# Folding the layer-0 bias term of the second CIN layer into the leftover pair products, and removing the separate row-sum path

A Trainium2 kernel in raw Bass, reviewed for correctness before it was run.

## The reference

~~~python
import numpy as np
import jax
import jax.numpy as jnp
def _softmax(x, axis=-1):
    return jax.nn.softmax(x, axis=axis)
def _gelu(x):
    return jax.nn.gelu(x, approximate=True)
def _silu(x):
    return jax.nn.silu(x)
def _sigmoid(x):
    return jax.nn.sigmoid(x)
def _layernorm(x, axis=-1, eps=1e-05):
    m = jnp.mean(x, axis=axis, keepdims=True)
    v = jnp.var(x, axis=axis, keepdims=True)
    return (x - m) / jnp.sqrt(v + eps)
def _scatter_add(tgt, idx, src, axis=0):
    return tgt.at[idx].add(src)
def _segment_sum(src, seg, n):
    return jax.ops.segment_sum(src, seg, n)
kernel_name = 'mk_dlrm_tower_d1_rec_r8_039e06'
def setup_inputs(seed: int=0):
    np.random.seed(seed)
    _w = jnp.asarray
    def _rec_inputs():
        import jax
        import jax.numpy as jnp
        _tk = jax.random.key(seed)
        dense_ctx = jax.random.normal(jax.random.fold_in(_tk, 190), (512, 16), jnp.float32)
        ids = jnp.stack([jax.random.randint(jax.random.fold_in(_tk, 200 + f), (512,), 0, v, jnp.int32) for f, v in enumerate([125000, 1000, 1250, 125000, 12500, 1000, 1000, 1250, 12500, 1250, 1250, 125000, 1250, 1250, 1000, 1250, 12500, 1000, 1000, 1250, 1000, 12500, 1250, 12500, 12500, 1250, 1250, 1000, 12500, 1250, 1250, 1000])], axis=1)
        tbl_0 = 0.05 * jax.random.normal(jax.random.fold_in(_tk, 500 + 0), (125000, 64), jnp.float32)
        tbl_1 = 0.05 * jax.random.normal(jax.random.fold_in(_tk, 500 + 1), (1000, 64), jnp.float32)
        tbl_2 = 0.05 * jax.random.normal(jax.random.fold_in(_tk, 500 + 2), (1250, 64), jnp.float32)
        tbl_3 = 0.05 * jax.random.normal(jax.random.fold_in(_tk, 500 + 3), (125000, 64), jnp.float32)
        tbl_4 = 0.05 * jax.random.normal(jax.random.fold_in(_tk, 500 + 4), (12500, 64), jnp.float32)
        tbl_5 = 0.05 * jax.random.normal(jax.random.fold_in(_tk, 500 + 5), (1000, 64), jnp.float32)
        tbl_6 = 0.05 * jax.random.normal(jax.random.fold_in(_tk, 500 + 6), (1000, 64), jnp.float32)
        tbl_7 = 0.05 * jax.random.normal(jax.random.fold_in(_tk, 500 + 7), (1250, 64), jnp.float32)
        tbl_8 = 0.05 * jax.random.normal(jax.random.fold_in(_tk, 500 + 8), (12500, 64), jnp.float32)
        tbl_9 = 0.05 * jax.random.normal(jax.random.fold_in(_tk, 500 + 9), (1250, 64), jnp.float32)
        tbl_10 = 0.05 * jax.random.normal(jax.random.fold_in(_tk, 500 + 10), (1250, 64), jnp.float32)
        tbl_11 = 0.05 * jax.random.normal(jax.random.fold_in(_tk, 500 + 11), (125000, 64), jnp.float32)
        tbl_12 = 0.05 * jax.random.normal(jax.random.fold_in(_tk, 500 + 12), (1250, 64), jnp.float32)
        tbl_13 = 0.05 * jax.random.normal(jax.random.fold_in(_tk, 500 + 13), (1250, 64), jnp.float32)
        tbl_14 = 0.05 * jax.random.normal(jax.random.fold_in(_tk, 500 + 14), (1000, 64), jnp.float32)
        tbl_15 = 0.05 * jax.random.normal(jax.random.fold_in(_tk, 500 + 15), (1250, 64), jnp.float32)
        tbl_16 = 0.05 * jax.random.normal(jax.random.fold_in(_tk, 500 + 16), (12500, 64), jnp.float32)
        tbl_17 = 0.05 * jax.random.normal(jax.random.fold_in(_tk, 500 + 17), (1000, 64), jnp.float32)
        tbl_18 = 0.05 * jax.random.normal(jax.random.fold_in(_tk, 500 + 18), (1000, 64), jnp.float32)
        tbl_19 = 0.05 * jax.random.normal(jax.random.fold_in(_tk, 500 + 19), (1250, 64), jnp.float32)
        tbl_20 = 0.05 * jax.random.normal(jax.random.fold_in(_tk, 500 + 20), (1000, 64), jnp.float32)
        tbl_21 = 0.05 * jax.random.normal(jax.random.fold_in(_tk, 500 + 21), (12500, 64), jnp.float32)
        tbl_22 = 0.05 * jax.random.normal(jax.random.fold_in(_tk, 500 + 22), (1250, 64), jnp.float32)
        tbl_23 = 0.05 * jax.random.normal(jax.random.fold_in(_tk, 500 + 23), (12500, 64), jnp.float32)
        tbl_24 = 0.05 * jax.random.normal(jax.random.fold_in(_tk, 500 + 24), (12500, 64), jnp.float32)
        tbl_25 = 0.05 * jax.random.normal(jax.random.fold_in(_tk, 500 + 25), (1250, 64), jnp.float32)
        tbl_26 = 0.05 * jax.random.normal(jax.random.fold_in(_tk, 500 + 26), (1250, 64), jnp.float32)
        tbl_27 = 0.05 * jax.random.normal(jax.random.fold_in(_tk, 500 + 27), (1000, 64), jnp.float32)
        tbl_28 = 0.05 * jax.random.normal(jax.random.fold_in(_tk, 500 + 28), (12500, 64), jnp.float32)
        tbl_29 = 0.05 * jax.random.normal(jax.random.fold_in(_tk, 500 + 29), (1250, 64), jnp.float32)
        tbl_30 = 0.05 * jax.random.normal(jax.random.fold_in(_tk, 500 + 30), (1250, 64), jnp.float32)
        tbl_31 = 0.05 * jax.random.normal(jax.random.fold_in(_tk, 500 + 31), (1000, 64), jnp.float32)
        _rk = jax.random.fold_in(_tk, 7)
        W_top1 = 0.0606339 * jax.random.normal(jax.random.fold_in(_tk, 801), (272, 512), jnp.float32)
        W_top2 = 0.0441942 * jax.random.normal(jax.random.fold_in(_tk, 802), (512, 256), jnp.float32)
        W_top3 = 0.0625 * jax.random.normal(jax.random.fold_in(_tk, 803), (256, 1), jnp.float32)
        b_top1 = jnp.zeros((512,), jnp.float32)
        b_top2 = jnp.zeros((256,), jnp.float32)
        return (dense_ctx, ids, tbl_0, tbl_1, tbl_2, tbl_3, tbl_4, tbl_5, tbl_6, tbl_7, tbl_8, tbl_9, tbl_10, tbl_11, tbl_12, tbl_13, tbl_14, tbl_15, tbl_16, tbl_17, tbl_18, tbl_19, tbl_20, tbl_21, tbl_22, tbl_23, tbl_24, tbl_25, tbl_26, tbl_27, tbl_28, tbl_29, tbl_30, tbl_31, W_top1, b_top1, W_top2, b_top2, W_top3)
    dense_ctx, ids, tbl_0, tbl_1, tbl_2, tbl_3, tbl_4, tbl_5, tbl_6, tbl_7, tbl_8, tbl_9, tbl_10, tbl_11, tbl_12, tbl_13, tbl_14, tbl_15, tbl_16, tbl_17, tbl_18, tbl_19, tbl_20, tbl_21, tbl_22, tbl_23, tbl_24, tbl_25, tbl_26, tbl_27, tbl_28, tbl_29, tbl_30, tbl_31, W_top1, b_top1, W_top2, b_top2, W_top3 = _rec_inputs()
    def _L0_rec_setup():
        import jax, jax.numpy as jnp
        import numpy as np
        NUM_COLS = 32
        EMBED_DIM = 64
        LAYER_DIMS = [128, 128]
        BATCH = 1024
        def _cin_layer(X, prev_x, W, b):
            bsz, m, d = X.shape
            h = prev_x.shape[1]
            x_i = jnp.einsum('bmd,bhd->bmhd', X, prev_x).reshape(bsz, m * h, d)
            x_i = jnp.einsum('oc,bcd->bod', W, x_i) + b[None, :, None]
            return x_i
        key = jax.random.key(seed)
        k_x, k_w0, k_w1 = jax.random.split(key, 3)
        X = jax.random.normal(k_x, (BATCH, NUM_COLS, EMBED_DIM), dtype=jnp.float32)
        in0 = NUM_COLS * NUM_COLS
        in1 = NUM_COLS * LAYER_DIMS[0]
        W0 = jax.random.normal(k_w0, (LAYER_DIMS[0], in0), dtype=jnp.float32) * (1.0 / np.sqrt(in0))
        b0 = jnp.zeros((LAYER_DIMS[0],), dtype=jnp.float32)
        W1 = jax.random.normal(k_w1, (LAYER_DIMS[1], in1), dtype=jnp.float32) * (1.0 / np.sqrt(in1))
        b1 = jnp.zeros((LAYER_DIMS[1],), dtype=jnp.float32)
        return {'X': X, 'W0': W0, 'b0': b0, 'W1': W1, 'b1': b1}
    _L0_rec_all = _L0_rec_setup()
    _L0_rec_in = {k: v for k, v in _L0_rec_all.items() if k in ('W0', 'b0', 'W1', 'b1')}
    del _L0_rec_all
    return {'dense_ctx': dense_ctx, 'ids': ids, 'tbl_0': tbl_0, 'tbl_1': tbl_1, 'tbl_2': tbl_2, 'tbl_3': tbl_3, 'tbl_4': tbl_4, 'tbl_5': tbl_5, 'tbl_6': tbl_6, 'tbl_7': tbl_7, 'tbl_8': tbl_8, 'tbl_9': tbl_9, 'tbl_10': tbl_10, 'tbl_11': tbl_11, 'tbl_12': tbl_12, 'tbl_13': tbl_13, 'tbl_14': tbl_14, 'tbl_15': tbl_15, 'tbl_16': tbl_16, 'tbl_17': tbl_17, 'tbl_18': tbl_18, 'tbl_19': tbl_19, 'tbl_20': tbl_20, 'tbl_21': tbl_21, 'tbl_22': tbl_22, 'tbl_23': tbl_23, 'tbl_24': tbl_24, 'tbl_25': tbl_25, 'tbl_26': tbl_26, 'tbl_27': tbl_27, 'tbl_28': tbl_28, 'tbl_29': tbl_29, 'tbl_30': tbl_30, 'tbl_31': tbl_31, 'W_top1': W_top1, 'b_top1': b_top1, 'W_top2': W_top2, 'b_top2': b_top2, 'W_top3': W_top3, 'L0_rec_W0': _L0_rec_in['W0'], 'L0_rec_b0': _L0_rec_in['b0'], 'L0_rec_W1': _L0_rec_in['W1'], 'L0_rec_b1': _L0_rec_in['b1']}
def reference(dense_ctx, ids, tbl_0, tbl_1, tbl_2, tbl_3, tbl_4, tbl_5, tbl_6, tbl_7, tbl_8, tbl_9, tbl_10, tbl_11, tbl_12, tbl_13, tbl_14, tbl_15, tbl_16, tbl_17, tbl_18, tbl_19, tbl_20, tbl_21, tbl_22, tbl_23, tbl_24, tbl_25, tbl_26, tbl_27, tbl_28, tbl_29, tbl_30, tbl_31, W_top1, b_top1, W_top2, b_top2, W_top3, L0_rec_W0, L0_rec_b0, L0_rec_W1, L0_rec_b1):
    import jax
    import jax.numpy as jnp
    def _L0_rec_ref(X, W0, b0, W1, b1):
        import jax, jax.numpy as jnp
        import numpy as np
        NUM_COLS = 32
        EMBED_DIM = 64
        LAYER_DIMS = [128, 128]
        BATCH = 1024
        def _cin_layer(X, prev_x, W, b):
            bsz, m, d = X.shape
            h = prev_x.shape[1]
            x_i = jnp.einsum('bmd,bhd->bmhd', X, prev_x).reshape(bsz, m * h, d)
            x_i = jnp.einsum('oc,bcd->bod', W, x_i) + b[None, :, None]
            return x_i
        prev_x = X
        cin_outs = []
        for W, b in ((W0, b0), (W1, b1)):
            x_i = _cin_layer(X, prev_x, W, b)
            cin_outs.append(x_i.sum(axis=2))
            prev_x = x_i
        return jnp.concatenate(cin_outs, axis=1)
    e = jnp.stack([tbl_0[ids[:, 0]], tbl_1[ids[:, 1]], tbl_2[ids[:, 2]], tbl_3[ids[:, 3]], tbl_4[ids[:, 4]], tbl_5[ids[:, 5]], tbl_6[ids[:, 6]], tbl_7[ids[:, 7]], tbl_8[ids[:, 8]], tbl_9[ids[:, 9]], tbl_10[ids[:, 10]], tbl_11[ids[:, 11]], tbl_12[ids[:, 12]], tbl_13[ids[:, 13]], tbl_14[ids[:, 14]], tbl_15[ids[:, 15]], tbl_16[ids[:, 16]], tbl_17[ids[:, 17]], tbl_18[ids[:, 18]], tbl_19[ids[:, 19]], tbl_20[ids[:, 20]], tbl_21[ids[:, 21]], tbl_22[ids[:, 22]], tbl_23[ids[:, 23]], tbl_24[ids[:, 24]], tbl_25[ids[:, 25]], tbl_26[ids[:, 26]], tbl_27[ids[:, 27]], tbl_28[ids[:, 28]], tbl_29[ids[:, 29]], tbl_30[ids[:, 30]], tbl_31[ids[:, 31]]], axis=1)
    z = _L0_rec_ref(e, L0_rec_W0, L0_rec_b0, L0_rec_W1, L0_rec_b1)
    z = z.reshape(z.shape[0], -1)
    h = jnp.concatenate([z, dense_ctx], axis=1)
    h = jnp.maximum(h @ W_top1 + b_top1, 0.0)
    h = jnp.maximum(h @ W_top2 + b_top2, 0.0)
    y = h @ W_top3
    return y
_drawn_inputs = setup_inputs
def setup_inputs(seed=0):
    import zlib
    import numpy as np
    out = dict(_drawn_inputs(seed))
    spreads = {'b_top1': (0.0, 0.507),
     'b_top2': (0.0, 0.559),
     'L0_rec_b0': (0.0, 0.1),
     'L0_rec_b1': (0.0, 0.1)}
    factors = {'tbl_0': 8.0,
     'tbl_1': 8.0,
     'tbl_2': 8.0,
     'tbl_3': 8.0,
     'tbl_4': 8.0,
     'tbl_5': 8.0,
     'tbl_6': 8.0,
     'tbl_7': 8.0,
     'tbl_8': 8.0,
     'tbl_9': 8.0,
     'tbl_10': 8.0,
     'tbl_11': 8.0,
     'tbl_12': 8.0,
     'tbl_13': 8.0,
     'tbl_14': 8.0,
     'tbl_15': 8.0,
     'tbl_16': 8.0,
     'tbl_17': 8.0,
     'tbl_18': 8.0,
     'tbl_19': 8.0,
     'tbl_20': 8.0,
     'tbl_21': 8.0,
     'tbl_22': 8.0,
     'tbl_23': 8.0,
     'tbl_24': 8.0,
     'tbl_25': 8.0,
     'tbl_26': 8.0,
     'tbl_27': 8.0,
     'tbl_28': 8.0,
     'tbl_29': 8.0,
     'tbl_30': 8.0,
     'tbl_31': 8.0,
     'L0_rec_W0': 8.0,
     'L0_rec_W1': 5.523,
     'dense_ctx': 3.219}
    for name, (base, spread) in spreads.items():
        noise = np.random.default_rng([zlib.crc32(name.encode()), seed]).standard_normal(out[name].shape)
        drawn = base * np.exp(spread * noise) if base else spread * noise
        out[name] = jnp.asarray(drawn.astype(out[name].dtype))
    for name, factor in factors.items():
        out[name] = (out[name] * factor).astype(out[name].dtype)
    return out
~~~

## The kernel before

This version passed the check below.

~~~python
from contextlib import ExitStack
import numpy as np
import concourse.bass as bass
from concourse import mybir
B, F, DE, H = 512, 32, 64, 128
P = 128
NC = B // P
HF = F // 2
NS = HF // 2
NN = 2 * (NS * HF + NS)
NX = HF * HF
BP = P // 2
KB = 4
NK = BP // KB
CL = 2 * P
CX = CL + F
NP = CX + F
XW = HF + NS
PPS = 3
F1, F2 = 512, 256
DC = 16
NQ = 4
NG = 8
XK = 7
NDT = F // 2 + 2
def bank_uses():
    pair, seven = [("x", 0, g) for g in range(NG)], []
    for c in range(NC):
        for k in range(NK):
            d = [("d", 0, n) for n in range(3 * k, 3 * k + 3)] if c == 0 and 3 * k < NDT else []
            pair += d[:1]
            if k:
                pair.append(("t", c, k - 1))
                seven.append(("t2", c, k - 1))
            pair += d[1:]
            if k == 2:
                seven.append(("s", c, 0))
            if c < NC - 1 and XK <= k < XK + NG:
                pair.append(("x", c + 1, k - XK))
        pair.append(("t", c, NK - 1))
        seven.append(("t2", c, NK - 1))
        if c:
            seven.append(("z0", c - 1, 0))
    seven.append(("z0", NC - 1, 0))
    return pair, {u: n for n, u in enumerate(seven)}
def build(nc, ids, tables, near_a, near_b, cross_a, cross_b, w1t, w0z, b0, b1, ctxt, wt1, bt1, wt2, bt2, wt3, out):
    f32, i32 = mybir.dt.float32, mybir.dt.int32
    ALU, ACT = mybir.AluOpType, mybir.ActivationFunctionType
    AX = mybir.AxisListType
    with ExitStack() as ctx:
        def sb(name, shape, dt=f32):
            return ctx.enter_context(nc.sbuf_tensor(name, shape, dt))
        def sem(name):
            return ctx.enter_context(nc.semaphore(name))
        xt_n, t_n, t2_n = BP * 2 * XW, 2 * F * P, 2 * F * F
        T_AT = 2 * xt_n
        T2_AT = T_AT + 2 * t_n
        MAIN_N = T2_AT + 2 * t2_n
        F_AT, W1_AT = T_AT + t_n, T2_AT
        D_AT = F_AT - F * NN
        assert F_AT + F * NX <= T2_AT and W1_AT + F * H <= MAIN_N and D_AT >= xt_n
        main = sb("main", [P, MAIN_N])
        XT = main[:, 0:T_AT].rearrange("p (c b m) -> p c b m", c=2, m=2 * XW)
        T = main[:, T_AT:T2_AT].rearrange("p (c t n b) -> p c t n b", c=2, t=2, b=BP)
        T2 = main[:, T2_AT:MAIN_N].rearrange("p (c m b) -> p c m b", c=2, b=BP)
        FX = main[:, F_AT:F_AT + F * NX].rearrange("p (m n) -> p m n", m=F)
        D = main[:, D_AT:F_AT].rearrange("p (m n) -> p m n", m=F)
        W1T = main[:, W1_AT:W1_AT + F * H].rearrange("p (m o) -> p m o", m=F)
        H2 = main[:, 0:2 * B].rearrange("p (k b) -> p k b", k=2)
        wt = T_AT + t_n
        WT1 = main[:, wt:wt + 2 * F1].rearrange("p (k n) -> p k n", k=2)
        WT1C = main[0:DC, wt + 2 * F1:wt + 3 * F1]
        WT2 = main[:, wt + 3 * F1:wt + 3 * F1 + 4 * F2].rearrange("p (k n) -> p k n", k=4)
        def in_main(at, dims):
            return bass.AP(main[:, 0:1].tensor, at, [[MAIN_N, P]] + dims)
        PP = sb("PP", [P, PPS, KB, NP])
        U = sb("U", [P, 2, 2 * CL])
        U2 = sb("U2", [P, 2, 2 * 2 * F])
        DT = sb("DT", [P, F, 2, H])
        DLT = sb("DLT", [P, 8, H])
        GL = sb("GL", [P, 2, 8, BP])
        GG = sb("GG", [P, 2, 8, BP])
        W0Z = sb("W0Z", [P, 8, H])
        ZT = sb("ZT", [P, 2, B])
        XG = sb("XG", [P, F + 1, DE])
        H1 = XG[:, 0:F, :].rearrange("p f d -> p (f d)").rearrange("p (k b) -> p k b", k=4)
        DL = GL[:, :, :, :].rearrange("p a m b -> p (a m b)").rearrange("p (m q r) -> p m q r", m=8, q=4)
        gg = GG[:, :, :, :].rearrange("p a m b -> p (a m b)")
        NEAR, NEAR_B = gg[:, 0:NN], gg[:, NN:2 * NN]
        zt = ZT[:, :, :].rearrange("p z b -> p (z b)")
        CROSS, CROSS_B = zt[:, 0:NX], zt[:, NX:2 * NX]
        CTX = sb("CTX", [DC, B])
        Y = U[0:1, 0, :]
        ident = sb("ident", [P, P])
        idx = sb("idx", [P, NC, F], i32)
        S = sb("S", [P, F])
        ST = sb("ST", [F, P])
        LS = sb("LS", [P, F])
        LT = sb("LT", [F, H])
        b0s, b1s = sb("b0s", [P, 1]), sb("b1s", [P, 1])
        b64 = sb("b64", [P, 2])
        bt1s, bt2s, wt3s = sb("bt1s", [P, 4]), sb("bt2s", [P, 2]), sb("wt3s", [P, 2])
        psum = ctx.enter_context(nc.psum_tensor("psum", [P, 8, 512], f32))
        bank = [psum[:, i, :] for i in range(8)]
        ids_in, cross_in, near_in, small_in = sem("ids_in"), sem("cross_in"), sem("near_in"), sem("small_in")
        w1_in = [sem(f"w1_in{i}") for i in range(4)]
        w0z_in, mlp_in = sem("w0z_in"), sem("mlp_in")
        id_zero, id_done = sem("id_zero"), sem("id_done")
        gathered = [sem(f"gathered{i}") for i in range(NQ)]
        zeroed = sem("zeroed")
        cross_sum, near_sum, b_sum = sem("cross_sum"), sem("near_sum"), sem("b_sum")
        v_mm, v_ev = sem("v_mm"), sem("v_ev")
        moved, left = sem("moved"), sem("left")
        dt_mm = sem("dt_mm")
        pair_act, pair_dve = sem("pair_act"), sem("pair_dve")
        lin_mm, lin_ev = sem("lin_mm"), sem("lin_ev")
        x_mm, st_mm, st_ev = sem("x_mm"), sem("st_mm"), sem("st_ev")
        b7_ev = sem("b7_ev")
        xt_full, s_red = sem("xt_full"), sem("s_red")
        pp_ready = sem("pp_ready")
        t_mm, u_ev = sem("t_mm"), sem("u_ev")
        tr_mm = sem("tr_mm")
        g_in = sem("g_in")
        z1_mm, z1_ev, z0_mm, z0_ev = sem("z1_mm"), sem("z1_ev"), sem("z0_mm"), sem("z0_ev")
        h1_mm, h1_ev, h2_mm, h2_ev = sem("h1_mm"), sem("h1_ev"), sem("h2_mm"), sem("h2_ev")
        y_mm, y_ev, out_done = sem("y_mm"), sem("y_ev"), sem("out_done")
        pair_uses, use7 = bank_uses()
        pair_bank, pair_out, counts = {}, {}, {pair_act: 0, pair_dve: 0}
        for i, use in enumerate(pair_uses):
            by = pair_dve if use[0] == "d" and use[2] % 3 != 1 else pair_act
            counts[by] += 1
            pair_bank[use] = 4 + i % 2
            pair_out[use] = by, counts[by]
        pair_before = dict(zip(pair_uses[2:], pair_uses))
        def coefficient_slot(n):
            if n < F // 2:
                return DT[:, 2 * n:2 * n + 2, :, :].rearrange("p a b o -> p (a b o)")
            n -= F // 2
            return DLT[:, 4 * n:4 * n + 4, :].rearrange("p a o -> p (a o)")
        block = ctx.enter_context(nc.Block())
        @block.sync
        def _(sp):
            sp.dma_start(idx[:, :, :], ids).then_inc(ids_in, 16)
            sp.dma_start(CROSS, cross_a).then_inc(cross_in, 16)
            sp.dma_start(CROSS_B, cross_b).then_inc(cross_in, 16)
            for i in range(4):
                sp.dma_start(W1T[:, 8 * i:8 * i + 8, :], w1t[:, 8 * i:8 * i + 8, :]).then_inc(w1_in[i], 16)
            sp.dma_start(W0Z[:, :, :], w0z).then_inc(w0z_in, 16)
            for c in range(NC):
                sp.wait_ge(b7_ev, use7["t2", c, NK - 1] + 1)
                if c:
                    sp.wait_ge(z0_mm, c)
                else:
                    sp.wait_ge(dt_mm, NDT)
                for q in range(4):
                    for h in range(2):
                        for dst, r in ((GL, 0), (GG, F)):
                            sp.dma_start(
                                dst[32 * q:32 * q + 32, h, :, :],
                                T2[64 * h + r:64 * h + r + F, c % 2, 8 * q:8 * q + 8, :],
                            ).then_inc(g_in, 16)
                if c == NC - 1:
                    sp.dma_start(WT1, wt1[0:2 * P, :].rearrange("(k p) n -> p k n", p=P)).then_inc(mlp_in, 16)
                    sp.dma_start(WT1C, wt1[2 * P:, :]).then_inc(mlp_in, 16)
                    sp.dma_start(WT2, wt2.rearrange("(k p) n -> p k n", p=P)).then_inc(mlp_in, 16)
            sp.wait_ge(y_ev, 1)
            sp.dma_start(out.rearrange("b o -> o b"), Y[:, :]).then_inc(out_done, 16)
            sp.wait_ge(out_done, 16)
        @block.gpsimd
        def _(pool):
            pool.memset(ident[:, :], 0.0).then_inc(id_zero, 1)
            pool.wait_ge(id_zero, 1)
            pool.affine_select(out=ident[:, :], in_=ident[:, :], compare_op=ALU.not_equal, fill=1.0, base=0,
                               pattern=[[-1, P]], channel_multiplier=1).then_inc(id_done, 1)
            pool.wait_ge(ids_in, 16)
            for c in range(NC):
                if c:
                    pool.wait_ge(s_red, 2 * c)
                for f in range(F):
                    if c and f % 8 == 0:
                        pool.wait_ge(gathered[f // 8], 128 * c)
                    if c and f % 4 == 0:
                        pool.wait_ge(x_mm, NG * (c - 1) + f // 4 + 1)
                    pool.indirect_dma_start(
                        out=XG[:, f, :], out_offset=None, in_=tables[f],
                        in_offset=bass.IndirectOffsetOnAxis(ap=idx[:, c, f:f + 1], axis=0),
                    ).then_inc(gathered[f // 8], 16)
        @block.vector
        def _(dve):
            v = nc.vector
            dve.wait_ge(cross_in, 32)
            v.tensor_tensor(CROSS, CROSS, CROSS_B, ALU.add).then_inc(cross_sum, 1)
            v.memset(PP[:, :, :, CL + 2 * NS:CX], 0.0).then_inc(zeroed, 1)
            v.memset(DL[:, :, :, 2 * NS:F], 0.0).then_inc(zeroed, 1)
            dve.wait_ge(near_in, 32)
            tiles, tiles_b = [x[:, 0:CL].rearrange("p (g n) -> p g n", g=2)[:, :, HF:] for x in (NEAR, NEAR_B)]
            v.tensor_tensor(tiles, tiles, tiles_b, ALU.add).then_inc(near_sum, 1)
            v.tensor_tensor(NEAR[:, CL:], NEAR[:, CL:], NEAR_B[:, CL:], ALU.add).then_inc(near_sum, 1)
            dve.wait_ge(small_in, 96)
            v.tensor_scalar_mul(b64[:, 0:1], b0s[:, :], float(DE)).then_inc(b_sum, 1)
            v.tensor_scalar_mul(b64[:, 1:2], b1s[:, :], float(DE)).then_inc(b_sum, 1)
            def move(half, second):
                if half == 0:
                    m0, col, mm, jj, ss = HF, 0, 1, NX + HF, (NX if second else HF)
                    base = F_AT
                else:
                    m0, col, mm, jj, ss = 0, P, HF, NX + 1, (NX if second else 1)
                    base = F_AT + HF * NX
                turn = 1 if half else -1
                for s in range(1 if second else 0, NS + 1):
                    if s == NS:
                        parts, at = ((0, NS),), D_AT + m0 * NN + CL + half * NS
                    else:
                        cut = HF - s if half else s
                        parts, at = ((0, cut), (cut, HF)), D_AT + m0 * NN + col + s * HF
                    for j0, j1 in parts:
                        if j1 == j0:
                            continue
                        d = in_main(at + j0, [[NN, HF], [1, j1 - j0]])
                        other = (j0 + turn * s) % HF
                        off = base + j0 * (jj - ss) + other * ss
                        last = v.tensor_tensor(d, d, in_main(off, [[mm, HF], [jj, j1 - j0]]), ALU.add)
                last.then_inc(moved, 1)
            def sum_rows(c):
                for q in range(NQ):
                    dve.wait_ge(gathered[q], 128 * (c + 1))
                if c:
                    dve.wait_ge(st_mm, c)
                v.tensor_reduce(S[:, :], XG[:, 0:F, :], AX.X, ALU.add).then_inc(s_red, 1)
                v.tensor_copy(XG[:, F, :], XG[:, 0, :]).then_inc(s_red, 1)
            for n, half in enumerate((1, 0)):
                dve.wait_ge(v_ev, F + HF * (n + 1))
                move(half, False)
                dve.wait_ge(moved, 2 * n + 1)
                move(half, True)
                if n == 0:
                    sum_rows(0)
            dve.wait_ge(moved, 4)
            v.tensor_copy(DL[:, :, :, 0:2 * NS],
                          D[:, :, CL:].rearrange("p (q m) r -> p m q r", q=4)).then_inc(left, 1)
            def repeat(c):
                dve.wait_ge(*pair_out["x", c, NG - 1])
                at = (c % 2) * xt_n
                v.tensor_copy(in_main(at, [[2 * XW, BP], [NS + F, 2], [1, NS]]),
                              in_main(at + HF, [[2 * XW, BP], [NS, 2], [1, NS]])).then_inc(xt_full, 1)
                dve.wait_ge(xt_full, c + 1)
            def products(c, k):
                n = NK * c + k
                if n >= PPS:
                    dve.wait_ge(t_mm, n - PPS + 1)
                pp = PP[:, n % PPS]
                x0 = (c % 2) * xt_n + KB * k * 2 * XW + NS
                for g in range(2):
                    at = x0 + g * HF
                    v.tensor_tensor(pp[:, :, g * P:(g + 1) * P].rearrange("p b (s j) -> p b s j", s=NS),
                                    in_main(at, [[2 * XW, KB], [0, NS], [1, HF]]),
                                    in_main(at, [[2 * XW, KB], [2 * g - 1, NS], [1, HF]]), ALU.mult)
                x = XT[:, c % 2, KB * k:KB * k + KB, NS:NS + F]
                v.tensor_copy(pp[:, :, CX:NP], x)
                x = x.rearrange("p b (g m) -> p b g m", g=2)
                v.tensor_tensor(pp[:, :, CL:CL + 2 * NS].rearrange("p b (g m) -> p b g m", g=2),
                                x[:, :, :, 0:NS], x[:, :, :, NS:HF], ALU.mult).then_inc(pp_ready, 1)
            repeat(0)
            products(0, 0)
            for c in range(NC):
                for k in range(1, NK):
                    products(c, k)
                    if c == 0:
                        for n in range(3 * k - 3, min(3 * k, NDT)):
                            if pair_out["d", 0, n][0] is pair_dve:
                                dve.wait_ge(dt_mm, n + 1)
                                v.tensor_copy(coefficient_slot(n), bank[pair_bank["d", 0, n]]).then_inc(pair_dve, 1)
                    if k == XK + NG - 2 and c < NC - 1:
                        sum_rows(c + 1)
                if c < NC - 1:
                    repeat(c + 1)
                    products(c + 1, 0)
            for k in (1, 3):
                dve.wait_ge(h1_mm, k + 1)
                v.tensor_scalar(H1[:, k, :], bank[k], bt1s[:, k:k + 1], 0.0, ALU.add, ALU.max).then_inc(h1_ev, 1)
            dve.wait_ge(h2_mm, 2)
            v.tensor_scalar(H2[:, 1, :], bank[5], bt2s[:, 1:2], 0.0, ALU.add, ALU.max).then_inc(h2_ev, 1)
        @block.scalar
        def _(act):
            a = nc.scalar
            def copy(dst, src):
                return a.activation(dst, src, ACT.Copy)
            for dst, src in ((NEAR, near_a), (NEAR_B, near_b)):
                act.dma_start(dst, src).then_inc(near_in, 16)
            for dst, src in ((b0s[:, :], b0), (b1s[:, :], b1), (bt1s[:, :], bt1), (bt2s[:, :], bt2),
                             (wt3s[:, :], wt3), (CTX[:, :], ctxt)):
                act.dma_start(dst, src).then_inc(small_in, 16)
            for m in range(F):
                act.wait_ge(v_mm, m + 1)
                copy(FX[:, m, :], bank[m % 4][:, 0:NX]).then_inc(v_ev, 1)
            act.wait_ge(lin_mm, 1)
            copy(LS[:, :], bank[6][:, 0:F]).then_inc(lin_ev, 1)
            act.wait_ge(lin_mm, 2)
            copy(LT[:, :], bank[6][0:F, 0:H]).then_inc(lin_ev, 1)
            for m in range(F):
                act.wait_ge(v_mm, F + m + 1)
                copy(D[:, m, :], bank[m % 4][:, 0:NN]).then_inc(v_ev, 1)
            def dt_out(n):
                if pair_out["d", 0, n][0] is pair_act:
                    act.wait_ge(dt_mm, n + 1)
                    copy(coefficient_slot(n), bank[pair_bank["d", 0, n]]).then_inc(pair_act, 1)
            def x_out(c, g):
                act.wait_ge(x_mm, NG * c + g + 1)
                src = bank[pair_bank["x", c, g]].rearrange("p (m b) -> p b m", m=4)
                xt = XT[:, c % 2]
                at = NS + 4 * g
                copy(xt[0:64, :, at:at + 4], src[0:64, 0:BP, :])
                n = 4 if g < NG - 1 else 3
                last = copy(xt[64:128, :, at + 1:at + 1 + n], src[64:128, BP:P, 0:n])
                if n == 3:
                    last = copy(xt[64:128, :, NS:NS + 1], src[64:128, BP:P, 3:4])
                last.then_inc(pair_act, 1)
            for g in range(NG):
                x_out(0, g)
            act.wait_ge(b_sum, 2)
            def moments_out(n):
                act.wait_ge(t_mm, n + 1)
                if n >= 2:
                    act.wait_ge(tr_mm, n - 1)
                src = psum[:, 2 * (n % 2):2 * (n % 2) + 2, :]
                copy(U[:, n % 2, :].rearrange("p (q n) -> p q n", q=2), src[:, :, 0:CL])
                copy(U2[:, n % 2, :].rearrange("p (q n) -> p q n", q=2), src[:, :, CL:NP]).then_inc(u_ev, 1)
            def transposed_out(c, k):
                n = NK * c + k
                act.wait_ge(tr_mm, n + 1)
                if k == 0 and c == 0:
                    act.wait_ge(moved, 4)
                if k == 0 and c >= 2:
                    act.wait_ge(g_in, 256 * (c - 1))
                src = bank[pair_bank["t", c, k]].rearrange("p (h t i m) -> p h t m i", h=2, t=2, i=KB)
                for h in range(2):
                    last = copy(T[:, (c + 1) % 2, :, F * h:F * h + F, KB * k:KB * k + KB], src[:, h])
                last.then_inc(pair_act, 1)
                copy(T2[:, c % 2, :, KB * k:KB * k + KB], bank[7][:, 0:P].rearrange("p (i m) -> p m i", i=KB)).then_inc(b7_ev, 1)
            def z1_out(c):
                act.wait_ge(z1_mm, c + 1)
                a.activation(ZT[:, 1, P * c:P * c + P], bank[6][:, 0:P], ACT.Identity, bias=b64[:, 1:2]).then_inc(z1_ev, 1)
            def z0_out(c):
                act.wait_ge(z0_mm, c + 1)
                a.activation(ZT[:, 0, P * c:P * c + P], bank[7][:, 0:P], ACT.Identity, bias=b64[:, 0:1]).then_inc(b7_ev, 1)
            for c in range(NC):
                for k in range(NK):
                    moments_out(NK * c + k)
                    if k:
                        transposed_out(c, k - 1)
                    if c == 0 and 3 * k < NDT:
                        dt_out(3 * k + 1)
                    if k == 2:
                        act.wait_ge(st_mm, c + 1)
                        copy(ST[:, :], bank[7][0:F, 0:P]).then_inc(b7_ev, 1)
                    if c < NC - 1 and XK <= k < XK + NG:
                        x_out(c + 1, k - XK)
                transposed_out(c, NK - 1)
                if c:
                    z1_out(c - 1)
                    z0_out(c - 1)
            z1_out(NC - 1)
            z0_out(NC - 1)
            for k in (0, 2):
                act.wait_ge(h1_mm, k + 1)
                a.activation(H1[:, k, :], bank[k], ACT.Relu, bias=bt1s[:, k:k + 1]).then_inc(h1_ev, 1)
            act.wait_ge(h2_mm, 1)
            a.activation(H2[:, 0, :], bank[4], ACT.Relu, bias=bt2s[:, 0:1]).then_inc(h2_ev, 1)
            act.wait_ge(y_mm, 1)
            copy(Y[:, :], bank[6][0:1, :]).then_inc(y_ev, 1)
        @block.tensor
        def _(pe):
            mm, transpose = nc.tensor.matmul, nc.tensor.transpose
            for n in range(2 * F):
                m = n % F
                if n == 0:
                    pe.wait_ge(cross_sum, 1)
                if n == F:
                    pe.wait_ge(near_sum, 2)
                if n < F and m % 8 == 0:
                    pe.wait_ge(w1_in[m // 8], 16)
                if n >= 4:
                    pe.wait_ge(v_ev, n - 3)
                cols, pairs = (NX, CROSS) if n < F else (NN, NEAR)
                mm(bank[m % 4][:, 0:cols], W1T[:, m, :], pairs, start=True, stop=True).then_inc(v_mm, 1)
                if n == F - 1:
                    pe.wait_ge(small_in, 96)
                    for i in range(F):
                        last = mm(bank[6][:, i:i + 1], W1T[:, i, :], b0s[:, :], start=True, stop=True)
                    last.then_inc(lin_mm, 1)
                    pe.wait_ge(lin_ev, 1)
                    pe.wait_ge(id_done, 1)
                    mm(bank[6][0:F, 0:H], LS[:, :], ident[:, :], start=True, stop=True).then_inc(lin_mm, 1)
            def coefficients(n):
                pe.wait_ge(*pair_out[pair_before["d", 0, n]])
                to = bank[pair_bank["d", 0, n]]
                for i in range(4):
                    src = D[:, 2 * n + i // 2, (i % 2) * P:(i % 2) * P + P] if n < 16 else \
                        DL[:, 4 * (n - 16) + i, :, :].rearrange("p q r -> p (q r)")
                    last = transpose(to[:, i * P:(i + 1) * P], src, ident[:, :])
                last.then_inc(dt_mm, 1)
            def bank7(*use):
                if use7[use]:
                    pe.wait_ge(b7_ev, use7[use])
            def x_group(c, g):
                if g == 0:
                    pe.wait_ge(gathered[0], 128 * (c + 1))
                if g % 2 and g < 7:
                    pe.wait_ge(gathered[g // 2 + 1], 128 * (c + 1))
                if g == 7:
                    pe.wait_ge(s_red, 2 * c + 2)
                if (use := ("x", c, g)) in pair_before:
                    pe.wait_ge(*pair_out[pair_before[use]])
                for i in range(4):
                    last = transpose(bank[pair_bank[use]][:, i * P:(i + 1) * P],
                                     XG[:, 4 * g + i:4 * g + i + 2, :].rearrange("p f d -> p (f d)"), ident[:, :])
                last.then_inc(x_mm, 1)
            for g in range(NG):
                x_group(0, g)
            pe.wait_ge(left, 1)
            pe.wait_ge(zeroed, 2)
            def moments(c, k):
                n = NK * c + k
                pe.wait_ge(pp_ready, n + 1)
                if n == 0:
                    pe.wait_ge(v_ev, 2 * F)
                if n >= 2:
                    pe.wait_ge(u_ev, n - 1)
                for i in range(KB):
                    for h in range(2):
                        lo = BP * h
                        last = mm(bank[2 * (n % 2) + h][F * i:F * i + F, 0:NP],
                                  XT[lo:lo + BP, c % 2, KB * k + i, NS:NS + F], PP[lo:lo + BP, n % PPS, i, :], start=True, stop=True)
                last.then_inc(t_mm, 1)
            def turn(c, k):
                n = NK * c + k
                pe.wait_ge(u_ev, n + 1)
                use = ("t", c, k)
                pe.wait_ge(*pair_out[pair_before[use]])
                for i in range(4):
                    transpose(bank[pair_bank[use]][:, i * P:(i + 1) * P], U[:, n % 2, i * P:(i + 1) * P], ident[:, :])
                bank7("t2", c, k)
                transpose(bank[7][:, 0:P], U2[:, n % 2, :], ident[:, :]).then_inc(tr_mm, 1)
            def contract(c):
                pe.wait_ge(b7_ev, use7["s", c, 0] + 1)
                if c:
                    pe.wait_ge(z1_ev, c)
                mm(bank[6][:, 0:P], LT[:, :], ST[:, :], start=True, stop=False)
                z = bank[6][:, 0:P].rearrange("p (h b) -> p h b", h=2)
                pe.wait_ge(*pair_out["t", c, NK - 1])
                for m in range(F):
                    for t in range(2):
                        mm(z, DT[:, m, t, :], T[:, (c + 1) % 2, t].rearrange("p (h m) b -> p h m b", h=2)[:, :, m, :],
                           start=False, stop=False)
                        yield
                pe.wait_ge(g_in, 256 * (c + 1))
                for m in range(8):
                    last = mm(z, DLT[:, m, :], GL[:, :, m, :], start=False, stop=m == 7)
                    if m < 7:
                        yield
                last.then_inc(z1_mm, 1)
                yield
            def gram(c):
                bank7("z0", c, 0)
                if c == 0:
                    pe.wait_ge(w0z_in, 16)
                z = bank[7][:, 0:P].rearrange("p (h b) -> p h b", h=2)
                for m in range(8):
                    last = mm(z, W0Z[:, m, :], GG[:, :, m, :], start=m == 0, stop=m == 7)
                last.then_inc(z0_mm, 1)
            def s_rows(c):
                pe.wait_ge(s_red, 2 * c + 1)
                bank7("s", c, 0)
                mm(bank[7][0:F, 0:P], S[:, :], ident[:, :], start=True, stop=True).then_inc(st_mm, 1)
            for c in range(NC):
                last_chunk = contract(c - 1) if c else iter(())
                for k in range(NK):
                    moments(c, k)
                    next(last_chunk, None)
                    next(last_chunk, None)
                    mine = range(3 * k, 3 * k + 3) if c == 0 and 3 * k < NDT else ()
                    for n in mine[:1]:
                        coefficients(n)
                    if k:
                        turn(c, k - 1)
                    for n in mine[1:]:
                        coefficients(n)
                    if k == 2:
                        s_rows(c)
                    next(last_chunk, None)
                    next(last_chunk, None)
                    if c < NC - 1 and XK <= k < XK + NG:
                        x_group(c + 1, k - XK)
                next(last_chunk, None)
                next(last_chunk, None)
                next(last_chunk, None)
                turn(c, NK - 1)
                for _ in last_chunk:
                    pass
                if c:
                    gram(c - 1)
            for _ in contract(NC - 1):
                pass
            gram(NC - 1)
            pe.wait_ge(mlp_in, 48)
            pe.wait_ge(z1_ev, NC)
            pe.wait_ge(b7_ev, use7["z0", NC - 1, 0] + 1)
            for k in range(4):
                cols = slice(k * P, (k + 1) * P)
                mm(bank[k], WT1[:, 0, cols], ZT[:, 0, :], start=True, stop=False)
                mm(bank[k], WT1[:, 1, cols], ZT[:, 1, :], start=False, stop=False)
                mm(bank[k], WT1C[:, cols], CTX[:, :], start=False, stop=True).then_inc(h1_mm, 1)
            pe.wait_ge(h1_ev, 4)
            for n in range(2):
                for k in range(4):
                    last = mm(bank[4 + n], WT2[:, k, n * P:(n + 1) * P], H1[:, k, :], start=k == 0, stop=k == 3)
                last.then_inc(h2_mm, 1)
            pe.wait_ge(h2_ev, 2)
            for k in range(2):
                last = mm(bank[6][0:1, :], wt3s[:, k:k + 1], H2[:, k, :], start=k == 0, stop=k == 1)
            last.then_inc(y_mm, 1)
def kernel(**inputs):
    import concourse.bacc as bacc
    from concourse.bass_utils import run_bass_kernel_spmd
    a = {n: np.asarray(x) for n, x in inputs.items()}
    w0 = a["L0_rec_W0"].reshape(H, F, F)
    i, j = [], []
    for shifts in (range(NS), range(NS, NS + 1)):
        for g in range(2):
            for s in shifts:
                for n in range(HF if s < NS else NS):
                    i.append(HF * g + n)
                    j.append(HF * g + (n + (s if g else -s)) % HF)
    arrays = {
        "ids": a["ids"].reshape(NC, P, F).transpose(1, 0, 2),
        **{f"tbl_{f}": a[f"tbl_{f}"] for f in range(F)},
        "near_a": w0[:, i, j], "near_b": w0[:, j, i],
        "cross_a": w0[:, :HF, HF:].reshape(H, NX), "cross_b": w0[:, HF:, :HF].transpose(0, 2, 1).reshape(H, NX),
        "w1t": a["L0_rec_W1"].reshape(H, F, H).transpose(2, 1, 0),
        "w0z": w0.reshape(H, F, 4, 8).transpose(2, 1, 3, 0).reshape(P, 8, H),
        "b0": a["L0_rec_b0"].reshape(H, 1), "b1": a["L0_rec_b1"].reshape(H, 1),
        "ctxt": a["dense_ctx"].T, "wt1": a["W_top1"], "bt1": a["b_top1"].reshape(4, P).T,
        "wt2": a["W_top2"], "bt2": a["b_top2"].reshape(2, P).T, "wt3": a["W_top3"].reshape(2, P).T,
    }
    arrays = {n: np.ascontiguousarray(x) for n, x in arrays.items()}
    nc = bacc.Bacc("TRN2", target_bir_lowering=False, num_devices=1)
    d = {n: nc.dram_tensor(f"in_{n}", x.shape, mybir.dt.from_np(x.dtype), kind="ExternalInput").ap()
         for n, x in arrays.items()}
    out = nc.dram_tensor("out", (B, 1), mybir.dt.float32, kind="ExternalOutput").ap()
    build(nc, d["ids"], [d[f"tbl_{f}"] for f in range(F)], d["near_a"], d["near_b"], d["cross_a"], d["cross_b"],
          d["w1t"], d["w0z"], d["b0"], d["b1"], d["ctxt"], d["wt1"], d["bt1"], d["wt2"], d["bt2"], d["wt3"], out)
    r = run_bass_kernel_spmd(nc, [{f"in_{n}": x for n, x in arrays.items()}], core_ids=[0])
    return r.results[0]["out"]
~~~

## The change

The first layer's bias contributes a term to the second layer that is linear in the embeddings. It used to have its own path: row sums S, their transpose ST, a coefficient matrix LT and an extra matmul per chunk. Here b0 becomes one more column of the near-pair matrix, so the existing W1 matmuls yield its coefficients. A column of ones in PP makes the existing moment matmuls yield the sums over the embedding axis. The S, ST, LS and LT buffers, their matmuls, copies and semaphores disappear, and the vector engine only copies field 0 behind field 31.

~~~diff
--- before.py
+++ after.py
@@ -8,8 +8,9 @@
 HF = F // 2
 NS = HF // 2
 NN = 2 * (NS * HF + NS)
 NX = HF * HF
+NL = NN + 1
 BP = P // 2
 KB = 4
 NK = BP // KB
 CL = 2 * P
@@ -32,10 +33,8 @@
             if k:
                 pair.append(("t", c, k - 1))
                 seven.append(("t2", c, k - 1))
             pair += d[1:]
-            if k == 2:
-                seven.append(("s", c, 0))
             if c < NC - 1 and XK <= k < XK + NG:
                 pair.append(("x", c + 1, k - XK))
         pair.append(("t", c, NK - 1))
         seven.append(("t2", c, NK - 1))
@@ -45,9 +44,8 @@
     return pair, {u: n for n, u in enumerate(seven)}
 def build(nc, ids, tables, near_a, near_b, cross_a, cross_b, w1t, w0z, b0, b1, ctxt, wt1, bt1, wt2, bt2, wt3, out):
     f32, i32 = mybir.dt.float32, mybir.dt.int32
     ALU, ACT = mybir.AluOpType, mybir.ActivationFunctionType
-    AX = mybir.AxisListType
     with ExitStack() as ctx:
         def sb(name, shape, dt=f32):
             return ctx.enter_context(nc.sbuf_tensor(name, shape, dt))
         def sem(name):
@@ -56,9 +54,9 @@
         T_AT = 2 * xt_n
         T2_AT = T_AT + 2 * t_n
         MAIN_N = T2_AT + 2 * t2_n
         F_AT, W1_AT = T_AT + t_n, T2_AT
-        D_AT = F_AT - F * NN
+        D_AT = F_AT - F * NL
         assert F_AT + F * NX <= T2_AT and W1_AT + F * H <= MAIN_N and D_AT >= xt_n
         main = sb("main", [P, MAIN_N])
         XT = main[:, 0:T_AT].rearrange("p (c b m) -> p c b m", c=2, m=2 * XW)
         T = main[:, T_AT:T2_AT].rearrange("p (c t n b) -> p c t n b", c=2, t=2, b=BP)
@@ -85,19 +83,16 @@
         XG = sb("XG", [P, F + 1, DE])
         H1 = XG[:, 0:F, :].rearrange("p f d -> p (f d)").rearrange("p (k b) -> p k b", k=4)
         DL = GL[:, :, :, :].rearrange("p a m b -> p (a m b)").rearrange("p (m q r) -> p m q r", m=8, q=4)
         gg = GG[:, :, :, :].rearrange("p a m b -> p (a m b)")
-        NEAR, NEAR_B = gg[:, 0:NN], gg[:, NN:2 * NN]
+        NEAR, NEAR_B = gg[:, 0:NN], gg[:, NL:NL + NN]
+        B0_NEAR, NEAR_L = gg[:, NN:NL], gg[:, 0:NL]
         zt = ZT[:, :, :].rearrange("p z b -> p (z b)")
         CROSS, CROSS_B = zt[:, 0:NX], zt[:, NX:2 * NX]
         CTX = sb("CTX", [DC, B])
         Y = U[0:1, 0, :]
         ident = sb("ident", [P, P])
         idx = sb("idx", [P, NC, F], i32)
-        S = sb("S", [P, F])
-        ST = sb("ST", [F, P])
-        LS = sb("LS", [P, F])
-        LT = sb("LT", [F, H])
         b0s, b1s = sb("b0s", [P, 1]), sb("b1s", [P, 1])
         b64 = sb("b64", [P, 2])
         bt1s, bt2s, wt3s = sb("bt1s", [P, 4]), sb("bt2s", [P, 2]), sb("wt3s", [P, 2])
         psum = ctx.enter_context(nc.psum_tensor("psum", [P, 8, 512], f32))
@@ -112,12 +107,11 @@
         v_mm, v_ev = sem("v_mm"), sem("v_ev")
         moved, left = sem("moved"), sem("left")
         dt_mm = sem("dt_mm")
         pair_act, pair_dve = sem("pair_act"), sem("pair_dve")
-        lin_mm, lin_ev = sem("lin_mm"), sem("lin_ev")
-        x_mm, st_mm, st_ev = sem("x_mm"), sem("st_mm"), sem("st_ev")
+        x_mm = sem("x_mm")
         b7_ev = sem("b7_ev")
-        xt_full, s_red = sem("xt_full"), sem("s_red")
+        xt_full, wrapped = sem("xt_full"), sem("wrapped")
         pp_ready = sem("pp_ready")
         t_mm, u_ev = sem("t_mm"), sem("u_ev")
         tr_mm = sem("tr_mm")
         g_in = sem("g_in")
@@ -174,9 +168,9 @@
                                pattern=[[-1, P]], channel_multiplier=1).then_inc(id_done, 1)
             pool.wait_ge(ids_in, 16)
             for c in range(NC):
                 if c:
-                    pool.wait_ge(s_red, 2 * c)
+                    pool.wait_ge(wrapped, c)
                 for f in range(F):
                     if c and f % 8 == 0:
                         pool.wait_ge(gathered[f // 8], 128 * c)
                     if c and f % 4 == 0:
@@ -189,11 +183,12 @@
         def _(dve):
             v = nc.vector
             dve.wait_ge(cross_in, 32)
             v.tensor_tensor(CROSS, CROSS, CROSS_B, ALU.add).then_inc(cross_sum, 1)
-            v.memset(PP[:, :, :, CL + 2 * NS:CX], 0.0).then_inc(zeroed, 1)
-            v.memset(DL[:, :, :, 2 * NS:F], 0.0).then_inc(zeroed, 1)
-            dve.wait_ge(near_in, 32)
+            v.memset(PP[:, :, :, CL + 2 * NS:CL + 2 * NS + 1], 1.0).then_inc(zeroed, 1)
+            v.memset(PP[:, :, :, CL + 2 * NS + 1:CX], 0.0).then_inc(zeroed, 1)
+            v.memset(DL[:, :, :, 2 * NS + 1:F], 0.0).then_inc(zeroed, 1)
+            dve.wait_ge(near_in, 48)
             tiles, tiles_b = [x[:, 0:CL].rearrange("p (g n) -> p g n", g=2)[:, :, HF:] for x in (NEAR, NEAR_B)]
             v.tensor_tensor(tiles, tiles, tiles_b, ALU.add).then_inc(near_sum, 1)
             v.tensor_tensor(NEAR[:, CL:], NEAR[:, CL:], NEAR_B[:, CL:], ALU.add).then_inc(near_sum, 1)
             dve.wait_ge(small_in, 96)
@@ -208,36 +203,32 @@
                     base = F_AT + HF * NX
                 turn = 1 if half else -1
                 for s in range(1 if second else 0, NS + 1):
                     if s == NS:
-                        parts, at = ((0, NS),), D_AT + m0 * NN + CL + half * NS
+                        parts, at = ((0, NS),), D_AT + m0 * NL + CL + half * NS
                     else:
                         cut = HF - s if half else s
-                        parts, at = ((0, cut), (cut, HF)), D_AT + m0 * NN + col + s * HF
+                        parts, at = ((0, cut), (cut, HF)), D_AT + m0 * NL + col + s * HF
                     for j0, j1 in parts:
                         if j1 == j0:
                             continue
-                        d = in_main(at + j0, [[NN, HF], [1, j1 - j0]])
+                        d = in_main(at + j0, [[NL, HF], [1, j1 - j0]])
                         other = (j0 + turn * s) % HF
                         off = base + j0 * (jj - ss) + other * ss
                         last = v.tensor_tensor(d, d, in_main(off, [[mm, HF], [jj, j1 - j0]]), ALU.add)
                 last.then_inc(moved, 1)
-            def sum_rows(c):
-                for q in range(NQ):
-                    dve.wait_ge(gathered[q], 128 * (c + 1))
-                if c:
-                    dve.wait_ge(st_mm, c)
-                v.tensor_reduce(S[:, :], XG[:, 0:F, :], AX.X, ALU.add).then_inc(s_red, 1)
-                v.tensor_copy(XG[:, F, :], XG[:, 0, :]).then_inc(s_red, 1)
+            def wrap_field(c):
+                dve.wait_ge(gathered[0], 128 * (c + 1))
+                v.tensor_copy(XG[:, F, :], XG[:, 0, :]).then_inc(wrapped, 1)
             for n, half in enumerate((1, 0)):
                 dve.wait_ge(v_ev, F + HF * (n + 1))
                 move(half, False)
                 dve.wait_ge(moved, 2 * n + 1)
                 move(half, True)
                 if n == 0:
-                    sum_rows(0)
+                    wrap_field(0)
             dve.wait_ge(moved, 4)
-            v.tensor_copy(DL[:, :, :, 0:2 * NS],
+            v.tensor_copy(DL[:, :, :, 0:2 * NS + 1],
                           D[:, :, CL:].rearrange("p (q m) r -> p m q r", q=4)).then_inc(left, 1)
             def repeat(c):
                 dve.wait_ge(*pair_out["x", c, NG - 1])
                 at = (c % 2) * xt_n
@@ -270,9 +261,9 @@
                             if pair_out["d", 0, n][0] is pair_dve:
                                 dve.wait_ge(dt_mm, n + 1)
                                 v.tensor_copy(coefficient_slot(n), bank[pair_bank["d", 0, n]]).then_inc(pair_dve, 1)
                     if k == XK + NG - 2 and c < NC - 1:
-                        sum_rows(c + 1)
+                        wrap_field(c + 1)
                 if c < NC - 1:
                     repeat(c + 1)
                     products(c + 1, 0)
             for k in (1, 3):
@@ -284,23 +275,19 @@
         def _(act):
             a = nc.scalar
             def copy(dst, src):
                 return a.activation(dst, src, ACT.Copy)
-            for dst, src in ((NEAR, near_a), (NEAR_B, near_b)):
+            for dst, src in ((NEAR, near_a), (NEAR_B, near_b), (B0_NEAR, b0)):
                 act.dma_start(dst, src).then_inc(near_in, 16)
             for dst, src in ((b0s[:, :], b0), (b1s[:, :], b1), (bt1s[:, :], bt1), (bt2s[:, :], bt2),
                              (wt3s[:, :], wt3), (CTX[:, :], ctxt)):
                 act.dma_start(dst, src).then_inc(small_in, 16)
             for m in range(F):
                 act.wait_ge(v_mm, m + 1)
                 copy(FX[:, m, :], bank[m % 4][:, 0:NX]).then_inc(v_ev, 1)
-            act.wait_ge(lin_mm, 1)
-            copy(LS[:, :], bank[6][:, 0:F]).then_inc(lin_ev, 1)
-            act.wait_ge(lin_mm, 2)
-            copy(LT[:, :], bank[6][0:F, 0:H]).then_inc(lin_ev, 1)
             for m in range(F):
                 act.wait_ge(v_mm, F + m + 1)
-                copy(D[:, m, :], bank[m % 4][:, 0:NN]).then_inc(v_ev, 1)
+                copy(D[:, m, :], bank[m % 4][:, 0:NL]).then_inc(v_ev, 1)
             def dt_out(n):
                 if pair_out["d", 0, n][0] is pair_act:
                     act.wait_ge(dt_mm, n + 1)
                     copy(coefficient_slot(n), bank[pair_bank["d", 0, n]]).then_inc(pair_act, 1)
@@ -349,11 +336,8 @@
                     if k:
                         transposed_out(c, k - 1)
                     if c == 0 and 3 * k < NDT:
                         dt_out(3 * k + 1)
-                    if k == 2:
-                        act.wait_ge(st_mm, c + 1)
-                        copy(ST[:, :], bank[7][0:F, 0:P]).then_inc(b7_ev, 1)
                     if c < NC - 1 and XK <= k < XK + NG:
                         x_out(c + 1, k - XK)
                 transposed_out(c, NK - 1)
                 if c:
@@ -380,18 +364,10 @@
                 if n < F and m % 8 == 0:
                     pe.wait_ge(w1_in[m // 8], 16)
                 if n >= 4:
                     pe.wait_ge(v_ev, n - 3)
-                cols, pairs = (NX, CROSS) if n < F else (NN, NEAR)
+                cols, pairs = (NX, CROSS) if n < F else (NL, NEAR_L)
                 mm(bank[m % 4][:, 0:cols], W1T[:, m, :], pairs, start=True, stop=True).then_inc(v_mm, 1)
-                if n == F - 1:
-                    pe.wait_ge(small_in, 96)
-                    for i in range(F):
-                        last = mm(bank[6][:, i:i + 1], W1T[:, i, :], b0s[:, :], start=True, stop=True)
-                    last.then_inc(lin_mm, 1)
-                    pe.wait_ge(lin_ev, 1)
-                    pe.wait_ge(id_done, 1)
-                    mm(bank[6][0:F, 0:H], LS[:, :], ident[:, :], start=True, stop=True).then_inc(lin_mm, 1)
             def coefficients(n):
                 pe.wait_ge(*pair_out[pair_before["d", 0, n]])
                 to = bank[pair_bank["d", 0, n]]
                 for i in range(4):
@@ -407,9 +383,9 @@
                     pe.wait_ge(gathered[0], 128 * (c + 1))
                 if g % 2 and g < 7:
                     pe.wait_ge(gathered[g // 2 + 1], 128 * (c + 1))
                 if g == 7:
-                    pe.wait_ge(s_red, 2 * c + 2)
+                    pe.wait_ge(wrapped, c + 1)
                 if (use := ("x", c, g)) in pair_before:
                     pe.wait_ge(*pair_out[pair_before[use]])
                 for i in range(4):
                     last = transpose(bank[pair_bank[use]][:, i * P:(i + 1) * P],
@@ -417,9 +393,9 @@
                 last.then_inc(x_mm, 1)
             for g in range(NG):
                 x_group(0, g)
             pe.wait_ge(left, 1)
-            pe.wait_ge(zeroed, 2)
+            pe.wait_ge(zeroed, 3)
             def moments(c, k):
                 n = NK * c + k
                 pe.wait_ge(pp_ready, n + 1)
                 if n == 0:
@@ -441,18 +417,16 @@
                     transpose(bank[pair_bank[use]][:, i * P:(i + 1) * P], U[:, n % 2, i * P:(i + 1) * P], ident[:, :])
                 bank7("t2", c, k)
                 transpose(bank[7][:, 0:P], U2[:, n % 2, :], ident[:, :]).then_inc(tr_mm, 1)
             def contract(c):
-                pe.wait_ge(b7_ev, use7["s", c, 0] + 1)
                 if c:
                     pe.wait_ge(z1_ev, c)
-                mm(bank[6][:, 0:P], LT[:, :], ST[:, :], start=True, stop=False)
                 z = bank[6][:, 0:P].rearrange("p (h b) -> p h b", h=2)
                 pe.wait_ge(*pair_out["t", c, NK - 1])
                 for m in range(F):
                     for t in range(2):
                         mm(z, DT[:, m, t, :], T[:, (c + 1) % 2, t].rearrange("p (h m) b -> p h m b", h=2)[:, :, m, :],
-                           start=False, stop=False)
+                           start=m == 0 and t == 0, stop=False)
                         yield
                 pe.wait_ge(g_in, 256 * (c + 1))
                 for m in range(8):
                     last = mm(z, DLT[:, m, :], GL[:, :, m, :], start=False, stop=m == 7)
@@ -467,12 +441,8 @@
                 z = bank[7][:, 0:P].rearrange("p (h b) -> p h b", h=2)
                 for m in range(8):
                     last = mm(z, W0Z[:, m, :], GG[:, :, m, :], start=m == 0, stop=m == 7)
                 last.then_inc(z0_mm, 1)
-            def s_rows(c):
-                pe.wait_ge(s_red, 2 * c + 1)
-                bank7("s", c, 0)
-                mm(bank[7][0:F, 0:P], S[:, :], ident[:, :], start=True, stop=True).then_inc(st_mm, 1)
             for c in range(NC):
                 last_chunk = contract(c - 1) if c else iter(())
                 for k in range(NK):
                     moments(c, k)
@@ -484,10 +454,8 @@
                     if k:
                         turn(c, k - 1)
                     for n in mine[1:]:
                         coefficients(n)
-                    if k == 2:
-                        s_rows(c)
                     next(last_chunk, None)
                     next(last_chunk, None)
                     if c < NC - 1 and XK <= k < XK + NG:
                         x_group(c + 1, k - XK)
~~~

## The check

The check is the build for the chip, then a run in the instruction-level simulator with its race detector on. The run must end, and the outputs must be finite and agree with the reference within bounds. The ways it can end:

A. it passes
B. a data race: two accesses to the same memory (SBUF, PSUM or DRAM) that nothing orders, a PSUM bank conflict among them
C. a semaphore race: a wait that different increments can meet, or an increment or clear that is not ordered with a wait and can change what the wait sees
D. deadlock or hang: instructions wait on each other for ever, whether the build finds the cycle, the simulator stops, or the run times out
E. NaN or inf turns up in an output or on the way
F. wrong values: finite, but they differ from the reference by more than the check allows
G. a read of memory that was never written or still holds another tile's data, or an access out of bounds
H. the build refuses the kernel: no space, an operand or instruction that the hardware rules do not allow, or a check of the builder such as low-precision accumulation
I. the chip stops the program with an error

## The review, before the run

**Algebra and layout: safe.** NN = 272 and NL = 273. `W1T[:, m, :]` against column 272 of `NEAR_L` gives D[o, m, 272] = Σ_h W1[o,m,h]·b0[h]. PP column 272 is 1.0, so the moment there is Σ_d x_m. It lands in row r = 16 of T2 and GL. DL[..., 16] meets it through DLT, because `0:2 * NS + 1` copies D columns 256..272.

**Initialisation: safe.** PP 256..271 come from products, 272 and 273..287 from memsets, 288..319 from the copy of x. DL 0..16 come from the copy and 17..31 from the memset. PE waits `zeroed` at 3, matching three memsets.

**Space: safe.** D_AT = 14336 − 32·273 = 5600, above xt_n = 3072. D overlaps XT slot 1 and T slot 0, as before. Both are written only after PE's coefficient transposes, through `x_mm` and `tr_mm`. In GG, NEAR is 0..271, b0 is 272 and NEAR_B is 273..544, out of 1024. The move strides use NL throughout.

**near_in: safe.** Three DMAs give 48. DVE waits for 48 before the adds that raise `near_sum`, so PE's read of column 272 is ordered.

**Bank 7: safe.** With "s" gone, `bank_uses`, PE and ACT agree: t2 for each k, then z0(c−1).

**Bank 6: safe.** The first contraction matmul now has `start=m == 0 and t == 0` over the whole z region. `z1_ev` protects reuse.

**XG column F: safe, by a new path.** `wrap_field(c+1)` waits only for `gathered[0]`, which no longer implies that `x_group(c, 7)` has read the old copy. DVE ran `repeat(c)` earlier, however. That waits for `x_out(c, 7)`, which waits for `x_mm` of group 7. Pool waits `wrapped` ≥ c before overwriting field 0.

**gathered: safe.** Each semaphore gets 8·16 = 128 per chunk. Next-chunk increments on quarters 1–3 wait for `x_mm` of groups 2, 4 and 6, after PE's waits at groups 1, 3 and 5.

**small_in: safe.** PE's own wait is gone, but DVE waits for 96, raises `b_sum`, ACT waits for it, and PE later waits on ACT before using CTX and wt3s.

**ident: not closed.** The deleted block also held `pe.wait_ge(id_done, 1)`, the only wait on `id_done` anywhere. Pool still writes ident with `affine_select(...).then_inc(id_done, 1)`, and nobody observes it. PE's first read of ident is now in `x_group(0, 0)`.

The waits in front of that read are `gathered[0]` ≥ 128 and earlier ones from DVE, ACT and the weight DMAs. Only `gathered[0]` comes from Pool, and it is raised by DMAs that Pool issues after `affine_select` in program order. Between them stands only `pool.wait_ge(ids_in, 16)`, which concerns the index load. The `id_zero` wait proves the memset finished, not the select.

Issue order is not completion. The Trainium skill's GPSIMD Engine Reference says consecutive Pool instructions do not form a barrier between the Q7 cores, and that completion gates only what waits on the instruction's semaphore. The kernel follows that rule elsewhere: it waits `id_zero` between memset and select on one engine, and `moved` and `xt_full` on DVE.

A gather's completion proves that the gather landed. No later Pool compute instruction raises a semaphore that could carry the select's completion to PE. In simulated time the select ends long before the first gather lands, so values should be right. The exposure is a write of ident and PE reads with no completion edge between them.

The open question is whether the detector lets a DMA inherit the completion of earlier compute on its issuing engine. If it does, the version passes.

**Deadlock and numerics: nothing found.** No removed increment is still awaited, and everything stays fp32.

Least trust: PE's reads of ident after the loss of the `id_done` wait.

A 0.35, B 0.57, C 0.02, D 0.01, E 0.005, F 0.02, G 0.01, H 0.01, I 0.005

Forecast: B.

## The result

The version failed with a data race.

~~~text
RaceCondition: Single-core race (core 0)
READ(ident) without proper synchronization with prior op WRITE(ident) which is Pool instruction #7, but this READ is only synchronized with Pool instructions through #5.
Prior Instruction I-142 :  PL TensorScalarAffineSelect out=[dt.float32@ident_set:[[128, 128], [1, 128]]] in=[R[Pool_val_1065353216_143], dt.float32@ident_set:[[128, 128], [1, 128]]] base=0 pattern=[[-1, 128]] channel_multiplier=1 compare_op=AluOpType.not_equal fill_value=nan  update:S[id_done]++1
Current Instruction I-1939 :  PE Matmult wait:S[gathered0]>=128 out=[dt.float32@psum_set+2048:[[4096, 128], [1, 128]]] in=[dt.float32@ident_set:[[128, 128], [1, 128]], dt.float32@XG_set:[[2112, 128], [1, 128]]] start_tensor_calc=True stop_tensor_calc=True is_transpose=True tile_size=(128, 128) tile_position=(0, 0) 
~~~

## The repair

A later version passed the same check. Against the failing version:

~~~diff
--- before.py
+++ after.py
@@ -391,6 +391,7 @@
                     last = transpose(bank[pair_bank[use]][:, i * P:(i + 1) * P],
                                      XG[:, 4 * g + i:4 * g + i + 2, :].rearrange("p f d -> p (f d)"), ident[:, :])
                 last.then_inc(x_mm, 1)
+            pe.wait_ge(id_done, 1)
             for g in range(NG):
                 x_group(0, g)
             pe.wait_ge(left, 1)
~~~

## Why

**The lost wait.** `ident` is built by two instructions in the Pool block. A memset raises `id_zero`, and an in-place `affine_select(...)` raises `id_done`. In the version before the change, one line in the whole kernel waited for the second: `pe.wait_ge(id_done, 1)`. It stood inside the `if n == F - 1:` block, ahead of the matmul that turned `LS` into `LT` with `ident`. All later PE readers of `ident` came after it in PE's own order, so the same wait covered them too.

The change deletes that block because `LS`, `LT` and the bank 6 matmuls that produced them are no longer needed. The wait goes with them. One other reader of `ident`, `s_rows`, is deleted too, while three stay: `x_group`, `coefficients` and `turn`. After the change `id_done` is raised once and nobody waits for it.

**Which read the tool stopped at.** The write is the `PL TensorScalarAffineSelect` with `update:S[id_done]++1`. The read is a PE transpose with `wait:S[gathered0]>=128`, which is `128 * (c + 1)` at c = 0.

Its output is `psum_set+2048`. Counted in fp32 elements of a 4096-element PSUM row, that is 4·512, the start of bank 4. `pair_bank` gives bank 4 to `("x", 0, 0)`. The `XG` operand starts at offset 0 with row step 33·64 = 2112. So this is trip g = 0, i = 0 of `x_group(0, ...)`, PE's first read of `ident`.

**Why `gathered[0]` does not order it.** PE's other waits up to there are on DVE, ACT and the weight DMAs from SP. None of those carries anything from Pool. The gathers are issued by Pool after the select in program order, but between the two stands only `pool.wait_ge(ids_in, 16)`, which is raised by SP's index load.

A gather's semaphore reports that the gather landed. The tool states the outcome: the write is Pool instruction #7, and the read is "only synchronized with Pool instructions through #5". The DMA did not bring the select's completion with it. The likely source of #5 is the memset, whose completion Pool itself observed through `pool.wait_ge(id_zero, 1)` before issuing the gathers. The numbering is not printed, so that detail is inferred.

**The repair.** The single added line `pe.wait_ge(id_done, 1)` restores the wait, now in front of `for g in range(NG):` and `x_group(0, g)`. That is ahead of PE's first read. Apart from the in-place select on Pool, only PE reads `ident`, the select is its last write, and `id_done` is never cleared. One wait therefore covers all trips of `x_group`, `coefficients` and `turn`.

It adds no cycle, since `id_done` depends only on Pool's own memset and select. It cures the ordering and does not merely silence the check: the missing completion edge now exists. The repair contains nothing else.

**What else the runs show.** The repaired version passes with the ones column, the NL strides, the three-way `zeroed`, the new `start` flag and the `wrapped` semaphore untouched. None of these needed changing for this check.

**What is not settled.** No output of the failing version is shown, so nothing says whether its values would have been right.

## On a chip

The Trainium skill's GPSIMD Engine Reference says that a Pool instruction's completion gates only what waits on its semaphore, and that consecutive Pool instructions are no barrier between the Q7 cores. Actual harm looks unlikely, because by code order PE first runs 64 matmuls and then waits for eight gathers that Pool issues after the select. A read that did come early would take a partly built identity into the transposes, and no chip run is shown.

## The review in hindsight

The review forecast the right letter and named the right place. The deciding step was to notice that the deleted block "also held `pe.wait_ge(id_done, 1)`, the only wait on `id_done` anywhere". It then grouped the waits ahead of `x_group(0, 0)` by their source and asked what the one that comes from Pool proves. Its statement that "A gather's completion proves that the gather landed" matches the tool's "only synchronized with Pool instructions through #5".

It left 0.35 on a pass because it did not know whether the detector lets a DMA inherit the completion of earlier compute on its issuing engine. The code gave a hint, which the review cited: Pool waits for `id_zero` between its own memset and select. The printed message now answers the question for this case. The places it closed as safe needed no edit in the version that passed.

## What to carry to other kernels

When a code path is deleted, treat each wait inside it as possibly serving readers outside it, because a wait covers everything later on that engine. After the edit, list every semaphore that is still incremented but no longer waited for, and find who reads the data it guarded. A DMA's completion semaphore shows that the DMA landed; it did not stand in here for the completion of a compute instruction that the same engine issued earlier.
